# A change to a kernel

A Trainium2 kernel in raw Bass. Each change is traced through the code before it is run; then its result is given, and at the end why.

## The inputs

The reference program's inputs, by name, type and shape:

~~~text
x: float32 [384, 1024]
src: int32 [6528]
dst: int32 [6528]
edge_type_5: int32 [6528]
L0_gnn_edge_type_weights: float32 [4]
L0_gnn_wq: float32 [1024, 1024]
L0_gnn_bq: float32 [1024]
L0_gnn_wk: float32 [1024, 1024]
L0_gnn_bk: float32 [1024]
L0_gnn_wv: float32 [1024, 1024]
L0_gnn_bv: float32 [1024]
L0_gnn_wiq: float32 [1024, 1024]
L0_gnn_biq: float32 [1024]
L0_gnn_wik: float32 [1024, 1024]
L0_gnn_bik: float32 [1024]
L0_gnn_wiv: float32 [1024, 1024]
L0_gnn_biv: float32 [1024]
L0_gnn_wo: float32 [1024, 1024]
L0_gnn_bo: float32 [1024]
L0_ffn_clip_x: float32 [1]
L0_ffn_clip_down: float32 [1]
L0_ffn_w_gate: float32 [352, 1024]
L0_ffn_w_up: float32 [352, 1024]
L0_ffn_w_down: float32 [1024, 352]
~~~

## The kernel

This version passes the check below. Parts that the changes do not touch are left out, as marked.

~~~python
from contextlib import ExitStack
import concourse.bass as bass
from concourse import mybir
F32 = mybir.dt.float32
F32R = mybir.dt.float32r
BF16 = mybir.dt.bfloat16
F16 = mybir.dt.float16
I32 = mybir.dt.int32
ALU = mybir.AluOpType
ACT = mybir.ActivationFunctionType
X_AXIS = mybir.AxisListType.X
AXES = (X_AXIS, mybir.AxisListType.XY)
P = 128
N = 384
NT = N // P
C = 1024
KT = C // P
PAIRS = 8
D = 64
HC = C // 2
E = 6528
EPS = 7
EC = 8 * EPS
ONE_HOT = (7, 6)
I_F = 352
I_TILES = [(0, P), (P, P), (2 * P, I_F - 2 * P)]
IT = len(I_TILES)
RING = 4
STAGE = 2
CV, CIV, CQ, CK, CPAIR, CO = 0, 8, 16, 24, 32, 48
CHUNKS = 56
AHEAD = 2
MAGIC = 1.5 * 2.0 ** 23
NO_EDGE = -1e30
QMAX = 127.0
LN_EPS = 1e-5
SCALE = 1.0 / D ** 0.5
BIAS_V, BIAS_Q, BIAS_K, BIAS_IQ, BIAS_IK, BIAS_IV = (KT * i for i in range(6))
CODE_LOW = -108
def gnn_ffn(nc, x, weights, biases, bias_o, edge_cols, edge_rows, edge_w, clips,
            w_gate_up, w_down, key_rows, down_scale_row, out):
    with ExitStack() as ctx:
        def sb(name, shape, dt):
            return ctx.enter_context(nc.sbuf_tensor(name, shape, dt))
        def sem(name):
            return ctx.enter_context(nc.semaphore(name))
        X = sb("X", [P, NT, C], F32)
        XT = [sb(f"XT{i}", [P, KT, N], F32R) for i in range(2)]
        AT = [sb(f"AT{i}", [P, KT, N], F32R) for i in range(2)]
        QT = [sb(f"QT{i}", [P, KT, N], F32R) for i in range(2)]
# ... lines 51 to 54 left out
        PT = [[sb(f"PT{h}{i}", [P, NT, N], F32R) for i in range(2)] for h in range(2)]
        QP = [sb(f"QP{h}", [P, N], F32R) for h in range(2)]
        KH = [sb(f"KH{h}", [P, N], F32R) for h in range(2)]
        KL = [sb(f"KL{h}", [P, N], F32R) for h in range(2)]
        ROWS = [slice(h * D, h * D + D) for h in range(2)]
        VP = [sb(f"VP{i}", [P, NT, P], F32R) for i in range(2)]
        guT = sb("guT", [P, KT, 2 * I_F], BF16)
        wdT = sb("wdT", [P, IT, C], BF16)
        ident = sb("ident", [P, P], F32)
        wide = sb("wide", [P, 5 * P], BF16)
        tri = sb("tri", [P, P], BF16)
        iota = sb("iota", [P, N], F16)
# ... lines 67 to 87 left out
        PS = ctx.enter_context(nc.psum_tensor("PS", [P, 8, HC], F32))
        PROJ, TPOSE, SCORE, OUT = 0, 2, 4, 6
        ACC = 4
# ... lines 91 to 98 left out
        SM = [scratch[:, h * NT * N:(h + 1) * NT * N].rearrange("p (t n) -> p t n", t=NT) for h in range(2)]
# ... lines 100 to 112 left out
        WO, GATE, UP, DOWN, RED = (0, 4, 6), (0, 1, 2), (3, 6, 7), (0, 1, 2, 3, 6, 7), ((2, 3), (4, 5))
        def wo_chunk(c):
            if c < RING:
                return [ring[i][:, c, :] for i in range(2)]
            area, at_c = (QT, (c - RING) * C) if c < 7 else (AT, 0)
            return [area[i][:, :, :].rearrange("p k n -> p (k n)")[:, at_c:at_c + C] for i in range(2)]
        def xq_ps(b):
            return PS[:, 4 + b, :].bitcast(BF16)[:, 0:2 * N].rearrange("p (k n) -> p k n", k=2)
# ... lines 121 to 130 left out
        dve_chain = sem("dve_chain")
# ... lines 132 to 172 left out
        red_b = sem("red_b")
# ... lines 174 to 192 left out
            def __init__(self, eng, s):
                self.eng, self.sem, self.n = eng, s, 0
            def link(self, ins):
                ins.then_inc(self.sem, 1)
                self.n = self.n + 1
            def join(self):
                self.eng.wait_ge(self.sem, self.n)
            def step(self, ins):
                self.link(ins)
                self.join()
        block = ctx.enter_context(nc.Block())
        @block.sync
        def _(sp):
            def load(c, slot):
                sp.dma_start(stage[:, slot, :], weights[bass.ds(c, 1), :, :].rearrange("c p n -> p (c n)")
                             ).then_inc(stage_in[slot], 16)
            def load_ffn(i, j):
                slot = j % 2
                sp.wait_ge(ffn_q, 4 * i + (j + 1))
                buf = 2 if (i, j) == (0, 1) else slot
                if j < IT:
                    sp.dma_start(gu_in[buf], w_gate_up[bass.ds(IT * i + j, 1), :, :].rearrange(
                        "s p (b n) -> p (s b) n", b=2)
                                 ).then_inc(ffn_in[slot], 16)
                sp.dma_start(dn_in[buf], w_down[bass.ds(4 * i + j, 1), :, :].rearrange("s p n -> p (s n)")
                             ).then_inc(ffn_in[slot], 16)
# ... lines 219 to 222 left out
            def chunks(first, last):
                with sp.Fori(first // 2, last // 2) as i:
                    for j in range(2):
                        sp.wait_ge(w_low, 2 * i + (j - 1))
                        load(2 * i + j, j)
# ... lines 228 to 231 left out
            def keys_and_chunks(first, last):
                with sp.Fori(first, last) as i:
                    for j in range(2):
                        sp.wait_ge(key_used, 2 * i + (j + 1))
                        sp.dma_start(key_bc[:, j, :, :], key_rows[bass.ds((2 * i + j) * EPS, EPS), :].unsqueeze(0)
                                     .to_broadcast([P, EPS, P])).then_inc(key_in[j], 16)
                        sp.wait_ge(w_low, 2 * i + (j + 3))
                        load(2 * i + (j + 4), j)
# ... lines 240 to 260 left out
            for m in range(NT):
                for hf in range(2):
                    cs = slice(hf * HC, (hf + 1) * HC)
                    sp.wait_ge(y_out[hf], m + 1)
                    sp.dma_start(out[m * P:(m + 1) * P, cs], X[:, m, cs]).then_inc(out_done, 16)
            sp.wait_ge(out_done, 16 * 2 * NT)
        @block.gpsimd
        def _(pool):
            pool.memset(ident[:, :], 0.0).then_inc(consts, 1)
            pool.memset(wide[:, :], 0.0).then_inc(consts, 1)
            pool.memset(tri[:, :], 1.0).then_inc(consts, 1)
            pool.memset(ones[:, :], 1.0).then_inc(consts, 1)
# ... lines 273 to 276 left out
            pool.affine_select(out=ident[:, :], in_=ident[:, :], compare_op=ALU.not_equal, fill=1.0,
                               base=0, pattern=[[-1, P]], channel_multiplier=1).then_inc(consts, 1)
            pool.affine_select(out=wide[:, 2 * P:3 * P], in_=wide[:, 2 * P:3 * P], compare_op=ALU.not_equal,
                               fill=1.0, base=0, pattern=[[-1, P]], channel_multiplier=1).then_inc(consts, 1)
            pool.affine_select(out=tri[:, :], in_=tri[:, :], compare_op=ALU.is_ge,
# ... lines 282 to 285 left out
            def low(c, slot):
                pool.wait_ge(w_high, c + 1)
                pool.tensor_tensor(ring[1][:, slot, :], stage[:, slot % STAGE, :],
                                   ring[0][:, slot, :].bitcast(F32), ALU.subtract).then_inc(w_low, 1)
            for c in range(CIV):
# ... lines 291 to 294 left out
                if c >= 2:
                    m, hf = (c - 2) // 2, c % 2
                    cs = slice(hf * HC, (hf + 1) * HC)
                    pool.tensor_tensor(X[:, m, cs], X[:, m, cs], bo_bc[:, cs], ALU.add).then_inc(bo_added, 1)
            with pool.Fori(0, 6) as i:
# ... lines 300 to 303 left out
            def spare_low(c):
                pool.wait_ge(w_high, c + 1)
                high, low_part = wo_chunk(c - CO)
                pool.tensor_tensor(low_part, stage[:, c % STAGE, :], high.bitcast(F32), ALU.subtract).then_inc(w_low, 1)
            def pair_v(u):
                pool.wait_ge(o_full, 2 * u + 1)
                pool.tensor_copy(VP[0][:, :, :], V2[:, :, bass.ds(u * P, P)]).then_inc(vp_high, 1)
                pool.wait_ge(vp_high, u + 1)
                pool.sem_inc(vp_seen, 1)
                pool.tensor_tensor(VP[1][:, :, :], V2[:, :, bass.ds(u * P, P)],
                                   VP[0][:, :, :].bitcast(F32), ALU.subtract).then_inc(vp_low, 1)
# ... lines 315 to 331 left out
        def _(act):
# ... lines 333 to 344 left out
            def high(c2, c, slot):
                act.wait_ge(stage_in[slot % STAGE], 16 * (c2 + 1))
                act.wait_ge(w_used, c + 1)
                act.activation(ring[0][:, slot, :], stage[:, slot % STAGE, :], ACT.Copy).then_inc(w_high, 1)
            def spare_high(c):
                act.wait_ge(stage_in[c % STAGE], 16 * (c // 2 + 1))
                act.wait_ge(w_used, RING + (CO if c == CHUNKS - 1 else CO - 1))
                act.activation(wo_chunk(c - CO)[0], stage[:, c % STAGE, :], ACT.Copy).then_inc(w_high, 1)
            def t_take(tau, bank, dst):
                act.wait_ge(t_full, tau + 1)
                act.activation(dst, PS[:, bank, 0:N], ACT.Copy).then_inc(t_high, 1)
# ... lines 356 to 362 left out
            def early(dst, chunk0, bias0):
                with act.Fori(0, 2) as i:
                    for j in range(4):
                        high(2 * i + ((chunk0 + AHEAD + j) // 2), 4 * i + (chunk0 + AHEAD + j), (j + AHEAD) % RING)
                        act.wait_ge(w_used, 4 * i + (RING + chunk0 + j + 1))
                        act.activation(dst[0][:, bass.ds(4 * i + j, 1), :].rearrange("p k n -> p (k n)"),
                                       PS[:, PROJ + j % 2, 0:N], ACT.Identity,
                                       bias=bias[:, bass.ds(4 * i + (bias0 + j), 1)]).then_inc(proj_high, 1)
# ... lines 371 to 394 left out
            def q_high(t):
                act.wait_ge(w_used, 2 * t + (RING + CPAIR + 1))
                for h, r in enumerate(ROWS):
                    ins = act.activation(QP[h][r, :], PS[r, PROJ, 0:N], ACT.Identity,
                                         bias=bias[r, bass.ds(t + BIAS_IQ, 1)])
                ins.then_inc(proj_high, 1)
            def k_high(t):
                act.wait_ge(w_used, 2 * t + (RING + CPAIR + 2))
                for h, r in enumerate(ROWS):
                    for to in (ROWS[1 - h], r):
                        ins = act.activation(KH[h][to, :], PS[r, PROJ + 1, 0:N], ACT.Identity,
                                             bias=bias[r, bass.ds(t + BIAS_IK, 1)])
                ins.then_inc(proj_high, 1)
            def exps(p, h):
                act.wait_ge(nb_ready, 2 * p + (h + 1))
                for m in range(NT):
                    ins = act.activation(SM[h][:, m, :], SM[h][:, m, :], ACT.Exp, scale=SCALE,
                                         bias=smx[:, 1, h * NT + m:h * NT + m + 1],
                                         accum_out=smx[:, 2, h * NT + m:h * NT + m + 1])
                ins.then_inc(exp_done, 1)
            def o_take(u, h):
                r = slice(h * D, h * D + D)
                act.wait_ge(o_full, 2 * u + (h + 2))
                act.activation(XT[0][r, bass.ds(u, 1), :].rearrange("p k n -> p (k n)"), PS[r, OUT + h, 0:N],
                               ACT.Identity, bias=bias[r, bass.ds(u + BIAS_IV, 1)]).then_inc(o_high, 1)
            def probs_high(u, first, last):
                for n in range(first, last):
                    t_take(6 * u + (8 + n), TPOSE + n % 2, PT[n // NT][0][:, n % NT, :])
# ... lines 423 to 432 left out
            def pair(u, half, c, slot):
                probs_high(u, 2, 4)
                k_high(u + 1)
                probs_high(u, 4, 6)
                high(half, c, slot)
                o_take(u, 0)
                high(half, c + 1, slot + 1)
                exps(u + 1, 0)
                q_high(u + 2)
                exps(u + 1, 1)
                probs_high(u + 1, 0, 2)
                o_take(u, 1)
# ... lines 445 to 462 left out
            o_take(7, 0)
            o_take(7, 1)
            chain.step(act.activation(rs[:, 4, :], kinds[:, 0:NT], ACT.Sqrt))
            for m in range(NT):
                act.wait_ge(var_ready, NT + m + 1)
                act.activation(rs[:, 1, m:m + 1], rs[:, 0, m:m + 1], ACT.Sqrt).then_inc(root_ready, 1)
                act.activation(V2[:, m, :], X[:, m, :], ACT.Identity, bias=nmean[:, m:m + 1]).then_inc(centred, 1)
            chain.step(act.activation(rs[:, 4, :], kinds[:, 0:NT], ACT.Sigmoid))
            act.wait_ge(centred, NT)
            act.wait_ge(x_scaled, 1)
            for hf in range(2):
                for m in range(NT):
                    half = V2[:, m, hf * HC:(hf + 1) * HC]
                    act.activation(half, half, ACT.Copy, scale=rs[:, 5, m:m + 1]).then_inc(t_ready, 1)
            for k in range(KT // 2):
                act.wait_ge(xqt_full, k + 1)
                act.activation(xqT[:, 2 * k:2 * k + 2, :], xq_ps(k % 2), ACT.Copy).then_inc(xqt_evac, 1)
            act.wait_ge(scales_ready, 1)
            for i, (_, iw) in enumerate(I_TILES):
                act.wait_ge(gu_full, i + 1)
                act.activation(sig[0:iw, i, :], PS[0:iw, GATE[i], 0:N], ACT.Sigmoid,
                               scale=wsc[0:iw, 2, i:i + 1]).then_inc(sig_ready, 1)
            act.wait_ge(h_scale, 1)
            for i, (_, iw) in enumerate(I_TILES):
                act.activation(hid[0:iw, i, :], hid[0:iw, i, :], ACT.Copy,
                               scale=gmx[0:iw, 12:13]).then_inc(ht_ready, 1)
            act.wait_ge(dsbc_in, 16)
            act.activation(ds_bc, ds_bc, ACT.Copy, scale=gmx[:, 10:11]).then_inc(ds_scaled, 1)
        @block.tensor
        def _(pe):
            pe.sem_inc(w_used, RING)
            pe.sem_inc(oh_used, EPS)
            pe.sem_inc(o_full, 1)
            pe.wait_ge(consts, 10)
            for m in range(NT):
                pe.wait_ge(y_ready, m + 1)
                for k in range(KT):
                    ins = pe.transpose(PS[:, k, m * P:(m + 1) * P], V2[:, m, k * P:(k + 1) * P], ident[:, :])
                    if m == NT - 1:
                        ins.then_inc(t_full, 1)
            def passes(outs, lhs, rhs, start, stop):
                for n, (a, b) in enumerate(((0, 0), (0, 1), (1, 0))):
                    ins = pe.matmul(outs, lhs[a], rhs[b], start=start and n == 0, stop=stop and n == 2,
                                    skip_group_check=True)
                return ins
            def begin(c, a):
                pe.wait_ge(w_low, c + 1)
                if a is not None:
                    pe.wait_ge(proj_low, a + 1)
            def part(slot, bank, src, ks, after=None, turned=False):
                w = [ring[i][:, slot, :].rearrange("p (k o) -> p k o", k=KT) for i in range(2)]
                for k in ks:
                    if turned:
                        pe.wait_ge(t_low, k + 3)
                    ins = passes(PS[:, PROJ + bank, 0:N], [w[i][:, k, :] for i in range(2)],
                                 [src[i][:, k, :] for i in range(2)], k == 0, k == KT - 1)
                    if after and k < KT - 1:
                        after(k)
                return ins
            def finish(ins):
                ins.then_inc(w_used, 1)
            def project(c, a, slot, src):
                begin(c, a)
                finish(part(slot, slot % 2, src, range(KT)))
            with pe.Fori(0, 2) as i:
                for j in range(4):
                    begin(4 * i + j, 4 * i + j)
                    pe.wait_ge(t_low, j + 3)
                    finish(part(j, j % 2, XT, range(KT), turned=j == 0))
            def ffn_turn(i, j):
                pe.wait_ge(ffn_q, 4 * i + (j + 3))
                pe.wait_ge(ffn_evac, 4 * i + (j + 1))
                if j < IT:
                    iw = I_TILES[j][1]
                    for k in range(KT):
                        pe.transpose(gu_ps[:, k, 0:iw], gu_q[0:iw, k // 4, k % 4 * P:(k % 4 + 1) * P], wide[0:iw, 2 * P:2 * P + iw])
                for t, (i0, iw) in enumerate(I_TILES):
                    ins = pe.transpose(dn_ps[0:iw, t, :], dn_q[:, i0:i0 + iw], wide[:, 2 * P:3 * P])
                ins.then_inc(ffn_full, 1)
            with pe.Fori(0, 2) as i:
                for j in range(4):
                    pe.wait_ge(w_low, 4 * i + (CIV + j + 1))
                    pe.wait_ge(proj_low, 2 * j + 4)
                    w = [ring[s][:, j, :].rearrange("p (k o) -> p k o", k=2) for s in range(2)]
                    for k2 in range(2):
                        k = 2 * j + k2
                        for m in range(NT):
                            if k == 0:
                                pe.wait_ge(acc_free, NT * i + (m + 1))
                            ins = passes(PS[:, ACC + m, :], [AT[s][:, k, m * P:(m + 1) * P] for s in range(2)],
                                         [w[s][:, k2, :] for s in range(2)], k == 0, k == KT - 1)
                    ins.then_inc(w_used, 1)
                    ffn_turn(i, j)
            pe.wait_ge(acc_free, 3 * NT)
            pe.wait_ge(diag_ready, 1)
            for s in range(NT):
                pe.matmul(PS[:, ACC + s, 0:N], diag[:, :], wide[:, (2 - s) * P:(5 - s) * P], start=True, stop=False,
                          skip_group_check=True)
            def edge(e, slot):
                pe.wait_ge(oh_ready, e + 1)
                for s in range(NT):
                    ins = pe.matmul(PS[:, ACC + s, 0:N], onehot[:, slot, 0, s * P:(s + 1) * P],
                                    onehot[:, slot, 1, :], start=False, stop=False, skip_group_check=True)
                ins.then_inc(oh_used, 1)
            with pe.Fori(0, 2) as i:
                for j in range(4):
                    first = 2 * sum(ONE_HOT) * i + (sum(ONE_HOT) * (j // 2) + ONE_HOT[0] * (j % 2))
                    begin(4 * i + (CQ + j), 4 * i + (8 + j))
                    finish(part(j, j % 2, XT, range(KT), lambda k: edge(first + k, k) if k < ONE_HOT[j % 2] else None))
            for s in range(NT):
                ins = pe.matmul(PS[:, ACC + s, 0:N], wide[:, 0:P], wide[:, 0:N], start=False, stop=True,
                                skip_group_check=True)
            ins.then_inc(code_full, 1)
            with pe.Fori(0, 2) as i:
                for j in range(4):
                    project(4 * i + (CK + j), 4 * i + (16 + j), j, XT)
            pe.wait_ge(ffn_evac, 8 + 1)
            pe.transpose(PS[0:KT, TPOSE, 0:P], dsc[:, 1, :], ident[:, :]).then_inc(ds_turned, 1)
            def score(p, m):
                for h in range(2):
                    pe.wait_ge(s_free, 6 * p + (2 * m + h + 1))
                    for k in (KH, KL):
                        ins = pe.matmul(PS[:, SCORE + h, 0:N], QP[h][:, m * P:(m + 1) * P], k[h][:, :],
                                        start=k is KH, stop=k is KL)
                    ins.then_inc(s_full, 1)
            def turn_probs(u, h, m):
                if m == 0:
                    pe.wait_ge(p_ready, 2 * u + (h + 1))
                pe.wait_ge(t_low, 6 * u + (8 + 3 * h + m + 1))
                for n in range(NT):
                    ins = pe.transpose(PS[:, TPOSE + (h * NT + m) % 2, n * P:(n + 1) * P],
                                       SM[h][:, n, m * P:(m + 1) * P], ident[:, :])
                ins.then_inc(t_full, 1)
            def weigh(u, h):
                pe.wait_ge(vp_low, u + 1)
                pe.wait_ge(t_low, 6 * u + (8 + 3 * h + 3 + 2))
                pe.wait_ge(o_low, 2 * u + (h + 1))
                for m in range(NT):
                    ins = passes(PS[:, OUT + h, 0:N], [VP[s][:, m, :] for s in range(2)],
                                 [PT[h][s][:, m, :] for s in range(2)], m == 0, m == NT - 1)
                ins.then_inc(o_full, 1)
            project(32, 24, 0, QT)
            project(33, 25, 1, AT)
            begin(34, 26)
            part(2, 0, QT, range(0, 4))
            pe.wait_ge(proj_low, 26 + 2)
            score(0, 0)
            part(2, 0, QT, range(4, 6))
            score(0, 1)
            finish(part(2, 0, QT, range(6, 8)))
            score(0, 2)
            begin(35, 27)
            part(3, 1, AT, range(0, 6))
            turn_probs(0, 0, 0)
            turn_probs(0, 0, 1)
            finish(part(3, 1, AT, range(6, 8)))
            def pair(u, c0, slot0):
                a0 = 2 * u + 28
                begin(c0, a0)
                part(slot0, 0, QT, range(0, 4))
                turn_probs(u, 0, 2)
                turn_probs(u, 1, 0)
                part(slot0, 0, QT, range(4, 6))
                turn_probs(u, 1, 1)
                turn_probs(u, 1, 2)
                finish(part(slot0, 0, QT, range(6, 8)))
                weigh(u, 0)
                pe.wait_ge(proj_low, a0 + 2)
                score(u + 1, 0)
                begin(c0 + 1, a0 + 1)
                part(slot0 + 1, 1, AT, range(0, 1))
                score(u + 1, 1)
                part(slot0 + 1, 1, AT, range(1, 2))
                score(u + 1, 2)
                part(slot0 + 1, 1, AT, range(2, 6))
                weigh(u, 1)
                finish(part(slot0 + 1, 1, AT, range(6, 8)))
                turn_probs(u + 1, 0, 0)
                turn_probs(u + 1, 0, 1)
            with pe.Fori(0, 3) as i:
                for b in range(2):
                    pair(2 * i + b, 4 * i + (36 + 2 * b), 2 * b)
            def output(m, hf, j):
                w = [chunk[:, :].rearrange("p (k o) -> p k o", k=2) for chunk in wo_chunk(4 * hf + j)]
                if m == 0:
                    pe.wait_ge(w_low, CO + 4 * hf + j + 1)
                    pe.wait_ge(o_low, 4 * (j + 1) + 2)
                for k2 in range(2):
                    k = 2 * j + k2
                    ins = passes(PS[:, WO[m] + hf, :], [XT[i][:, k, m * P:(m + 1) * P] for i in range(2)],
                                 [w[i][:, k2, :] for i in range(2)], k == 0, k == KT - 1)
                if j == 3:
                    ins.then_inc(wo_full, 1)
            pe.wait_ge(proj_low, 39 + 2)
            output(0, 0, 0)
            turn_probs(6, 0, 2)
            turn_probs(6, 1, 0)
            output(0, 0, 1)
            turn_probs(6, 1, 1)
            turn_probs(6, 1, 2)
            pe.wait_ge(proj_low, 40 + 2)
            score(7, 0)
            score(7, 1)
            weigh(6, 0)
            score(7, 2)
            weigh(6, 1)
            output(0, 0, 2)
            turn_probs(7, 0, 0)
            turn_probs(7, 0, 1)
            output(0, 1, 0)
            turn_probs(7, 0, 2)
            turn_probs(7, 1, 0)
            output(0, 1, 1)
            turn_probs(7, 1, 1)
            turn_probs(7, 1, 2)
            weigh(7, 0)
            output(0, 1, 2)
            weigh(7, 1)
            for m in range(NT):
                for hf in range(2):
                    for j in range(3 if m == 0 else 0, 4):
                        output(m, hf, j)
            def reduce_max(n):
                row, all_rows = RED[n]
                for i in range(3):
                    pe.wait_ge(red_t, 3 * n + i + 1)
                    ins = pe.transpose(PS[0:1, row, i * P:(i + 1) * P], gmx[:, 4 * n + i:4 * n + i + 1], ident[:, :])
                ins.then_inc(red_b, 1)
                pe.wait_ge(red_m, n + 1)
                pe.matmul(PS[:, all_rows, 0:1], ones[:, :], gmx[0:1, 8:9], start=True, stop=True).then_inc(red_b, 1)
            reduce_max(0)
            def turn_ints(k):
                pe.wait_ge(xq_ready, k // 2 * NT + NT)
                if k >= 2:
                    pe.wait_ge(xqt_evac, k - 1)
                for k2 in range(2):
                    for m in range(NT):
                        cs = slice((k % 2 * 2 + k2) * P, (k % 2 * 2 + k2 + 1) * P)
                        ins = pe.transpose(xq_ps(k % 2)[:, k2, m * P:(m + 1) * P], xq[k // 2][:, m, cs],
                                           wide[:, 2 * P:3 * P])
                ins.then_inc(xqt_full, 1)
            for hf in range(2):
                turn_ints(2 * hf)
                turn_ints(2 * hf + 1)
                pe.wait_ge(xqt_evac, 2 * hf + 2)
                for g in range(2):
                    for i, (i0, iw) in enumerate(I_TILES):
                        for k in range(4 * hf, 4 * hf + 4):
                            ins = pe.matmul(PS[0:iw, (GATE, UP)[g][i], 0:N], guT[:, k, g * I_F + i0:g * I_F + i0 + iw],
                                            xqT[:, k, :], start=(k == 0), stop=(k == KT - 1), skip_group_check=True)
                        if hf == 1:
                            ins.then_inc(gu_full, 1)
            reduce_max(1)
            for t in range(2 * NT):
                m, hf = t // 2, t % 2
                for i, (_, iw) in enumerate(I_TILES):
                    if t == 0:
                        pe.wait_ge(hq_ready, i + 1)
                    ins = pe.matmul(PS[:, DOWN[t], :], hq[0:iw, i, m * P:(m + 1) * P],
                                    wdT[0:iw, i, hf * HC:(hf + 1) * HC], start=(i == 0), stop=(i == IT - 1))
                ins.then_inc(d_full, 1)
        @block.vector
        def _(dve):
            chain = Chain(dve, dve_chain)
            dve.sem_inc(t_low, 2)
            dve.sem_inc(proj_low, 2)
            dve.sem_inc(acc_free, NT)
            dve.sem_inc(key_used, 2)
            dve.sem_inc(ffn_q, 2)
            dve.sem_inc(ffn_evac, 1)
            dve.sem_inc(s_free, 2)
            dve.sem_inc(o_low, 2)
            def moments(m):
                for g in range(2):
                    chain.link(dve.bn_stats(stats[:, m, g, :], X[:, m, g * HC:(g + 1) * HC]))
                chain.join()
                chain.step(dve.bn_aggr(mv[:, m, :], stats[:, m, :, :].rearrange("p a b -> p (a b)")))
                dve.tensor_scalar(rs[:, 0, m:m + 1], mv[:, m, 1:2], LN_EPS, None, ALU.add).then_inc(var_ready, 1)
            def norm(n, m):
                v, root, inv, two = (rs[:, c, m:m + 1] for c in range(4))
                dve.wait_ge(root_ready, NT * n + m + 1)
                chain.step(dve.reciprocal(inv, root))
                chain.step(dve.scalar_tensor_tensor(two, inv, v, root, ALU.mult, ALU.add))
                chain.step(dve.tensor_scalar(two, two, 0.5, None, ALU.mult))
                chain.step(dve.reciprocal(inv, two))
                dve.tensor_scalar(V2[:, m, :], X[:, m, :], mv[:, m, 0:1], inv,
                                  ALU.subtract, ALU.mult).then_inc(y_ready, 1)
            for m in range(NT):
                dve.wait_ge(x_in[m], 16)
                moments(m)
                if m:
                    norm(0, m - 1)
            norm(0, NT - 1)
            dve.wait_ge(edges_in, 2 * 16)
            dve.scalar_tensor_tensor(key_row[:, :], edge_row[:, 0, :], float(N), edge_row[:, 1, :],
                                     ALU.mult, ALU.add).then_inc(keys_made, 1)
            def t_rest(tau, bank, high, low):
                dve.wait_ge(t_high, tau + 1)
                dve.tensor_tensor(low, PS[:, bank, 0:N], high.bitcast(F32), ALU.subtract).then_inc(t_low, 1)
            for k in range(KT):
                t_rest(k, k, XT[0][:, k, :], XT[1][:, k, :])
            SRC, DST, KEY, TYP, NEG, VAL = range(6)
            chain.link(dve.tensor_copy(ecol[:, SRC, :], edges[:, 0, :]))
            chain.link(dve.tensor_copy(ecol[:, DST, :], edges[:, 1, :]))
            chain.step(dve.tensor_scalar(ecol[:, TYP, :], edges[:, 2, :], 4.0, -1.0, ALU.min, ALU.add))
            chain.link(dve.scalar_tensor_tensor(ecol[:, KEY, :], ecol[:, SRC, :], float(N), ecol[:, DST, :],
                                                ALU.mult, ALU.add))
            chain.step(dve.tensor_scalar(ecol[:, NEG, :], ecol[:, TYP, :], 0.0, 4.0, ALU.is_lt, ALU.mult))
            chain.step(dve.tensor_tensor(ecol[:, TYP, :], ecol[:, TYP, :], ecol[:, NEG, :], ALU.add))
            chain.step(dve.tensor_scalar(ecol[:, TYP, :], ecol[:, TYP, :], 0.25, 1.0, ALU.mult, ALU.add))
            dve.wait_ge(consts, 10)
            chain.step(dve.tensor_scalar(code_e[:, :], code_e[:, :], 23, None, ALU.logical_shift_left))
            chain.link(dve.tensor_tensor(ecol[:, VAL, :], ecol[:, TYP, :], code_e[:, :].bitcast(F32), ALU.mult))
            chain.link(dve.tensor_copy(iota[:, :], iota_i))
            chain.link(dve.memset(gmx[:, 4:4 + IT], 0.0))
            dve.tensor_scalar(diag[:, :], ident[:, :], 1.75 * 2.0 ** (CODE_LOW - 4), None,
                              ALU.mult).then_inc(diag_ready, 1)
            for h in range(2):
                chain.link(dve.memset(KL[h][ROWS[1 - h], :].bitcast(F32), 0.0))
            def tile_low(a, k, b, dst, col):
                dve.wait_ge(proj_high, a + 1)
                at_k = [dst[s][:, bass.ds(k, 1), :].rearrange("p k n -> p (k n)") for s in range(2)]
                dve.scalar_tensor_tensor(at_k[1], PS[:, PROJ + b, 0:N], bias[:, bass.ds(col, 1)],
                                         at_k[0].bitcast(F32), ALU.add, ALU.subtract).then_inc(proj_low, 1)
            dve.wait_ge(small_in, 3 * 16)
            def to_ints(both, turned):
                for src, _, sc, col in both:
                    chain.link(dve.tensor_reduce(sc[:, 0, col], src, AXES[len(src.shape) - 2], ALU.max, apply_absolute_value=True))
                chain.join()
                for _, _, sc, col in both:
                    chain.link(dve.tensor_scalar(sc[:, 1, col], sc[:, 0, col], 1.0 / QMAX, None, ALU.mult))
                chain.join()
                for _, _, sc, col in both:
                    chain.link(dve.reciprocal(sc[:, 2, col], sc[:, 1, col]))
                chain.join()
                for src, _, sc, col in both:
                    chain.link(dve.tensor_scalar(src, src, sc[:, 2, col], MAGIC, ALU.mult, ALU.add))
                chain.join()
                dve.wait_ge(ffn_evac, turned)
                for src, q, _, _ in both:
                    ins = dve.tensor_scalar(q, src, MAGIC, None, ALU.subtract)
                ins.then_inc(ffn_q, 1)
            def later_edge(s, b, n):
                dve.wait_ge(key_in[b], n)
                cols = bass.ds(s * EPS, EPS) if not isinstance(s, int) else slice(s * EPS, (s + 1) * EPS)
                dve.wait_ge(key_used, s + 2)
                chain.step(dve.tensor_tensor(same[:, :, :], key_bc[:, b, :, :],
                                             ecol[:, KEY, cols].unsqueeze(2).to_broadcast([P, EPS, P]),
                                             ALU.is_equal))
                chain.step(dve.tensor_tensor(same[:, :, :], same[:, :, :],
                                             tri[:, :].unsqueeze(1).to_broadcast([P, EPS, P]), ALU.mult))
                dve.tensor_reduce(dup[:, cols], same[:, :, :], X_AXIS, ALU.max).then_inc(key_used, 1)
            def ffn_step(i, j):
                dve.wait_ge(ffn_in[j % 2], [64 * i + 32, 48 * i + 32, 64 * i + 64, 48 * i + 48][j])
                buf = 2 if (i, j) == (0, 1) else j % 2
                gu = [(gu_in[buf], gu_q, wsc, bass.ds(IT * i + j, 1))] if j < IT else []
                to_ints(gu + [(dn_in[buf], dn_q, dsc, bass.ds(4 * i + j, 1))], 4 * i + (j + 1))
            base = chain.n
            with dve.Fori(0, 3) as i:
                for b in range(2):
                    chain.n = 4 * i + (base + 2 * b)
                    tile_low(2 * i + b, 2 * i + b, b, AT, 2 * i + (BIAS_V + b))
                    later_edge(2 * i + b, b, 16 * i + 16)
            chain.n = base + 12
            tile_low(6, 6, 0, AT, BIAS_V + 6)
            later_edge(6, 0, 4 * 16)
            ffn_step(0, 0)
            tile_low(7, 7, 1, AT, BIAS_V + 7)
            ffn_step(0, 1)
            later_edge(7, 1, 4 * 16)
            dve.wait_ge(key_used, 8 + 2)
            chain.step(dve.tensor_scalar(dup[:, :], dup[:, :], -1.0, 1.0, ALU.mult, ALU.add))
            chain.step(dve.tensor_tensor(ecol[:, VAL, :], ecol[:, VAL, :], dup[:, :], ALU.mult))
            for s in range(2, 8):
                ffn_step(s // 4, s % 4)
            dve.wait_ge(ffn_full, 8)
            def one_hot(first, before, n):
                for s in range(n):
                    e = first + s
                    dve.wait_ge(oh_used, before + (min(s, ONE_HOT[1] - 1) + 1 + EPS))
                    dve.tensor_scalar(onehot[:, s, 0, :], iota[:, :], ecol[:, SRC, bass.ds(e, 1)],
                                      ecol[:, VAL, bass.ds(e, 1)], ALU.is_equal, ALU.mult)
                    dve.tensor_scalar(onehot[:, s, 1, :], iota[:, :], ecol[:, DST, bass.ds(e, 1)],
                                      None, ALU.is_equal).then_inc(oh_ready, 1)
            def q_tile(s, b):
                tile_low(s + 8, s, b, QT, s + BIAS_Q)
            ROUND = sum(ONE_HOT)
            one_hot(0, -EPS, ONE_HOT[0])
            with dve.Fori(0, 3) as i:
                one_hot(ROUND * i + ONE_HOT[0], ROUND * i, ONE_HOT[1])
                q_tile(2 * i, 0)
                one_hot(ROUND * i + ROUND, ROUND * i + ONE_HOT[0], ONE_HOT[0])
                q_tile(2 * i + 1, 1)
            one_hot(3 * ROUND + ONE_HOT[0], 3 * ROUND, ONE_HOT[1])
            q_tile(6, 0)
            q_tile(7, 1)
            dve.wait_ge(soft_in, 2)
            chain.step(dve.scalar_tensor_tensor(ew[:, 4, :], ew[:, 0, :], 0.0, ew[:, 3, :], ALU.max, ALU.add))
            chain.step(dve.tensor_scalar(ew[:, 5, :], ew[:, 4, :], 1.0 / SCALE, None, ALU.mult))
            chain.step(dve.tensor_scalar(clip[:, 2, :], clip[:, 1, :], 1.0, None, ALU.add))
            chain.step(dve.reciprocal(clip[:, 3, :], clip[:, 2, :]))
            chain.step(dve.tensor_scalar(clip[:, 2, :], clip[:, 3, :], 1.0 / QMAX, None, ALU.mult))
            code = PS[:, ACC:ACC + NT, 0:N]
            dve.wait_ge(code_full, 1)
            kind = SM[0].bitcast(I32)
            chain.step(dve.tensor_scalar(kind, code.bitcast(I32), 21, 3, ALU.logical_shift_right, ALU.bitwise_and))
            chain.step(dve.tensor_scalar(mask, code, 0.0, NO_EDGE, ALU.is_equal, ALU.mult))
            base = chain.n
            with dve.Fori(0, 4) as w:
                chain.n = 2 * w + base
                tile_low(2 * w + 16, 2 * w, 0, AT, 2 * w + BIAS_K)
                chain.step(dve.tensor_scalar(SM[1], kind, kinds[:, bass.ds(w, 1)], ew[:, 5, bass.ds(w, 1)],
                                             ALU.is_equal, ALU.mult))
                tile_low(2 * w + 17, 2 * w + 1, 1, AT, 2 * w + (BIAS_K + 1))
                chain.step(dve.tensor_tensor(mask, mask, SM[1], ALU.add))
            chain.n = base + 8
            dve.wait_ge(ds_turned, 1)
            dve.tensor_copy(ds_row[:, :], PS[0:KT, TPOSE, 0:P]).then_inc(ds_made, 1)
            def q_low(t):
                dve.wait_ge(proj_high, 2 * t + 25)
                for h, r in enumerate(ROWS):
                    ins = dve.scalar_tensor_tensor(QP[h][ROWS[1 - h], :], PS[r, PROJ, 0:N],
                                                   bias[r, bass.ds(t + BIAS_IQ, 1)],
                                                   QP[h][r, :].bitcast(F32), ALU.add, ALU.subtract)
                ins.then_inc(proj_low, 1)
            def k_low(t):
                dve.wait_ge(proj_high, 2 * t + 26)
                for h, r in enumerate(ROWS):
                    ins = dve.scalar_tensor_tensor(KL[h][r, :], PS[r, PROJ + 1, 0:N], bias[r, bass.ds(t + BIAS_IK, 1)],
                                                   KH[h][r, :].bitcast(F32), ALU.add, ALU.subtract)
                ins.then_inc(proj_low, 1)
            def masked(p, m):
                for h in range(2):
                    dve.wait_ge(s_full, 6 * p + (2 * m + h + 1))
                    dve.sem_inc(s_seen, 1)
                    dve.tensor_tensor_reduce(SM[h][:, m, :], PS[:, SCORE + h, 0:N], mask[:, m, :], 1.0, -3e38,
                                             ALU.add, ALU.max, smx[:, 0, h * NT + m:h * NT + m + 1]
                                             ).then_inc(s_free, 1)
            def negate(p):
                dve.wait_ge(s_free, 6 * p + (6 + 2))
                for h in range(2):
                    hs = slice(h * NT, (h + 1) * NT)
                    dve.tensor_scalar(smx[:, 1, hs], smx[:, 0, hs], -SCALE, None, ALU.mult).then_inc(nb_ready, 1)
            def normalise(p, h):
                hs = slice(h * NT, (h + 1) * NT)
                dve.wait_ge(exp_done, 2 * p + (h + 1))
                chain.step(dve.reciprocal(smx[:, 3, hs], smx[:, 2, hs]))
                for m in range(NT):
                    ins = dve.tensor_scalar(SM[h][:, m, :], SM[h][:, m, :], smx[:, 3, h * NT + m:h * NT + m + 1],
                                            None, ALU.mult)
                ins.then_inc(p_ready, 1)
            def o_rest(u, h):
                r = slice(h * D, h * D + D)
                at_u = [XT[s][r, bass.ds(u, 1), :].rearrange("p k n -> p (k n)") for s in range(2)]
                dve.wait_ge(o_high, 2 * u + (h + 1))
                dve.scalar_tensor_tensor(at_u[1], PS[r, OUT + h, 0:N], bias[r, bass.ds(u + BIAS_IV, 1)],
                                         at_u[0].bitcast(F32), ALU.add, ALU.subtract).then_inc(o_low, 1)
# ... lines 920 to 928 left out
            def probs_low(u, first, last):
                for n in range(first, last):
                    t_rest(6 * u + (8 + n), TPOSE + n % 2, PT[n // NT][0][:, n % NT, :], PT[n // NT][1][:, n % NT, :])
            probs_low(0, 0, 2)
            def pair(u, proj=True):
                probs_low(u, 2, 4)
                k_low(u + 1)
# ... lines 936 to 957 left out
            def greatest(n):
                row, all_rows = RED[n]
                dve.wait_ge(red_b, 2 * n + 1)
                dve.tensor_reduce(gmx[0:1, 8:9], PS[0:1, row, 0:3 * P], X_AXIS, ALU.max).then_inc(red_m, 1)
                dve.wait_ge(red_b, 2 * n + 2)
                chain.step(dve.tensor_tensor(gmx[:, 9 + n:10 + n], PS[:, all_rows, 0:1], clip[:, 2, n:n + 1], ALU.mult))
            most, least, over, under = (smx[:, c, :] for c in range(4))
            for m in range(NT):
                mean, inv = mv[:, m, 0:1], rs[:, 2, m:m + 1]
                for hf in range(2):
                    t = 2 * m + hf
                    cs = slice(hf * HC, (hf + 1) * HC)
                    dve.wait_ge(wo_full, t + 1)
                    dve.sem_inc(s_seen, 1)
                    chain.step(dve.tensor_tensor_reduce(X[:, m, cs], PS[:, WO[m] + hf, :], X[:, m, cs], 1.0, -3e38,
                                                        ALU.add, ALU.max, most[:, t:t + 1]))
                    chain.link(dve.bn_stats(stats[:, m, hf, :], X[:, m, cs]))
                    if t < 2 * NT - 1:
                        chain.link(dve.tensor_reduce(least[:, t:t + 1], X[:, m, cs], X_AXIS, ALU.min))
# ... lines 977 to 999 left out
            def round_off(src, dst):
                chain.step(dve.tensor_scalar(src, src, QMAX, -QMAX - 1.0, ALU.min, ALU.max))
                return dve.tensor_scalar(dst, src, MAGIC, MAGIC, ALU.add, ALU.subtract)
            for hf in range(2):
                for m in range(NT):
                    dve.wait_ge(t_ready, NT * hf + m + 1)
                    round_off(V2[:, m, hf * HC:(hf + 1) * HC], xq[hf][:, m, :]).then_inc(xq_ready, 1)
            for i, (_, iw) in enumerate(I_TILES):
                sg, ht = sig[0:iw, i, :], hid[0:iw, i, :]
# ... lines 1009 to 1012 left out
            for i, (_, iw) in enumerate(I_TILES):
                ht = hid[0:iw, i, :]
                dve.wait_ge(gu_full, IT + i + 1)
                chain.step(dve.scalar_tensor_tensor(ht, PS[0:iw, UP[i], 0:N], wsc[0:iw, 2, IT + i:IT + i + 1], ht,
                                                    ALU.mult, ALU.mult))
                dve.tensor_reduce(gmx[0:iw, 4 + i:5 + i], ht, X_AXIS, ALU.max, apply_absolute_value=True
                                  ).then_inc(red_t, 1)
            greatest(1)
# ... lines 1021 to 1033 left out
NAMES = ["x", "weights", "biases", "bias_o", "edge_cols", "edge_rows", "edge_w", "clips",
# ... lines 1035 to 1039 left out
    def tiles(w):
        return np.asarray(w).reshape(KT, P, KT, P).transpose(0, 3, 2, 1).reshape(KT, P, C)
    def halves(w):
        return np.asarray(w).reshape(2, HC, 4, 2, P).transpose(0, 2, 4, 3, 1).reshape(8, P, C)
# ... lines 1044 to 1062 left out
def kernel(**inputs):
# ... lines 1064 to 1068 left out
    args = [nc.dram_tensor(f"in_{n}", arrays[f"in_{n}"].shape, mybir.dt.from_np(arrays[f"in_{n}"].dtype),
                           kind="ExternalInput").ap() for n in NAMES]
    key_rows = nc.dram_tensor("key_rows", (EC, P), F32, kind="Internal").ap()
    down_scale_row = nc.dram_tensor("down_scale_row", (C,), F32, kind="Internal").ap()
    out = nc.dram_tensor("out", (N, C), F32, kind="ExternalOutput").ap()
# ... lines 1074 to 1077 left out
~~~

## The check

Each version is built for the chip and then run in the instruction-level simulator with its race detector on. The run must end, and the outputs must be finite and agree with the reference within bounds. A version can fail by a data race, a semaphore race, a deadlock, NaN or inf, wrong values, a read of memory that it has not written, or a refusal by the build. The simulator fills memory that was never written with NaN and refuses most reads of bytes that still belong to an earlier tile.

## Change 1, to the kernel above

~~~diff
--- before.py
+++ after.py
@@ -660,10 +660,10 @@
             output(0, 0, 1)
             turn_probs(6, 1, 1)
             turn_probs(6, 1, 2)
+            weigh(6, 0)
             pe.wait_ge(proj_low, 40 + 2)
             score(7, 0)
             score(7, 1)
-            weigh(6, 0)
             score(7, 2)
             weigh(6, 1)
             output(0, 0, 2)
@@ -678,19 +678,28 @@
             weigh(7, 0)
             output(0, 1, 2)
             weigh(7, 1)
-            for m in range(NT):
+            output(1, 0, 0)
+            output(0, 0, 3)
+            output(0, 1, 3)
+            for m in range(1, NT):
                 for hf in range(2):
-                    for j in range(3 if m == 0 else 0, 4):
+                    for j in range(1 if (m, hf) == (1, 0) else 0, 4):
                         output(m, hf, j)
+            def keep_clock(n):
+                for _ in range(n):
+                    pe.matmul(PS[:, 0, 0:N], wide[:, 0:P], wide[:, 0:N], start=True, stop=True)
             def reduce_max(n):
                 row, all_rows = RED[n]
                 for i in range(3):
                     pe.wait_ge(red_t, 3 * n + i + 1)
                     ins = pe.transpose(PS[0:1, row, i * P:(i + 1) * P], gmx[:, 4 * n + i:4 * n + i + 1], ident[:, :])
+                    if n == 1 and i < 2:
+                        keep_clock(2)
                 ins.then_inc(red_b, 1)
                 pe.wait_ge(red_m, n + 1)
                 pe.matmul(PS[:, all_rows, 0:1], ones[:, :], gmx[0:1, 8:9], start=True, stop=True).then_inc(red_b, 1)
             reduce_max(0)
+            keep_clock(14)
             def turn_ints(k):
                 pe.wait_ge(xq_ready, k // 2 * NT + NT)
                 if k >= 2:
@@ -713,6 +722,7 @@
                         if hf == 1:
                             ins.then_inc(gu_full, 1)
             reduce_max(1)
+            keep_clock(8)
             for t in range(2 * NT):
                 m, hf = t // 2, t % 2
                 for i, (_, iw) in enumerate(I_TILES):
~~~

### Trace

1. The diff, hunk by hunk.
- Hunk 1: `weigh(6, 0)` moves ahead of `pe.wait_ge(proj_low, 40 + 2)`, `score(7, 0)` and `score(7, 1)`. Touches bank OUT+0 = 6, banks SCORE 4 and 5, `VP`, `PT[0]`, semaphores `vp_low`, `t_low`, `o_low`, `o_full`, `s_free`.
- Hunk 2a: `output(1, 0, 0)` now comes before `output(0, 0, 3)` and `output(0, 1, 3)`; the loop runs from m = 1 and skips (1, 0, 0). Touches banks WO[1] = 4, 0, 1, `XT`, `wo_chunk(0)`, `w_low`, `o_low`, `wo_full`.
- Hunk 2b: new `keep_clock(n)`, matmuls into `PS[:, 0, 0:N]` from `wide`, no wait and no increment. Called twice in `reduce_max(1)`, and with 14 after `reduce_max(0)`.
- Hunk 3: `keep_clock(8)` after `reduce_max(1)`, bank 0.

2. Hunk 1, the waits of `weigh(6, 0)`: `vp_low` ≥ 7, `t_low` ≥ 36 + 13 = 49, `o_low` ≥ 13.
- `t_low` starts at 2 and gains one per tau, so 49 needs tau 0 to 46. Tau 46 is `turn_probs(6, 0, 2)`, issued earlier.
- `vp_low` ≥ 7 comes from `pair_v(6)`, which waits `o_full` ≥ 13: 1 + 12 after `weigh(5, 1)`, issued in the loop.
- `o_low` starts at 2; 13 needs 11 `o_rest` calls, up to `o_rest(5, 0)`.
- Can the earlier position deadlock? The new order (turns, `weigh(u, 0)`, `proj_low` wait, `score`) is that of the PE `pair`. None of the three producers waits on `s_full`. The ACT and DVE tails for u = 6 (lines 445 to 462, 936 to 957) are left out; the printed lines form no cycle.

3. Hunk 1, the wait it no longer follows. `weigh` touches `VP`, `PT` and bank 6, while `proj_low` ≥ 42 guards `QP`, `KH`, `KL`; that wait still precedes `score(7, 0)`. Bank 6 was last read by `o_rest(5, 0)`, which `o_low` ≥ 13 covers. `o_full` still counts 14 for (6, 0) and 15 for (6, 1).

4. Hunk 2a, `output(1, 0, 0)` writes bank 4, the score bank of h = 0. Has `masked(7, 2)` finished reading it? `turn_probs(7, 0, 0)` waits `p_ready` ≥ 15, from `normalise(7, 0)`, behind `exp_done`, `nb_ready` and `negate(7)`, whose wait is `s_free` ≥ 50 = 2 + 48 masked reads. Bank 4 is free.
- With m = 1 the two waits are skipped. It reads `XT[:, 0:2]` and chunk 0; `output(0, 0, 0)` already waited `w_low` ≥ 49 and `o_low` ≥ 6 (2 + 4 rests, u = 0 and 1).
- k == 0 carries `start`; the matmuls in between go to banks 0 and 1, so the written-bits of bank 4 stay set for j = 1 to 3.
- `wo_full` order stays (0,0), (0,1), (1,0), (1,1), (2,0), (2,1), matching `t + 1`. Every (m, hf, j) is issued once.

5. `keep_clock` operands. `wide[:, 0:P]` and `wide[:, 0:N]` are BF16 in SBUF, set by Pool before `pe.wait_ge(consts, 10)`. The output is 384 fp32 columns, inside one 512-column bank. Both are legal.

6. `keep_clock(14)` after `reduce_max(0)`. Bank 0 last held WO[0] + 0, read by DVE at t = 0 under `chain.step`, whose join precedes `greatest(0)` on DVE. PE waits `red_m` ≥ 1 from `greatest(0)` before the 14 matmuls, so that read is complete. The next real writer is GATE[0] with `start=(k == 0)`; the Trainium skill, PSUM — Partial Sum Buffer, states that matmuls start and complete in program order. RED[0] uses banks 2 and 3. This call is clean.

7. `keep_clock(2)` in `reduce_max(1)`, i = 0. Bank 0 is GATE[0]. Its printed reader is ACT: `act.activation(sig[0:iw, i, :], PS[0:iw, GATE[i], 0:N], ACT.Sigmoid, ...).then_inc(sig_ready, 1)`. A DVE reader may lie in lines 1009 to 1012, which are left out.
- PE waits `red_t` ≥ 3 + 0 + 1 = 4. That increment is the `tensor_reduce` on `ht` for i = 0 in the second DVE loop, which starts after the whole first loop (`sg, ht = sig[...], hid[...]`) for i = 0, 1, 2.
- Is the sigmoid read of bank 0 ordered ahead of this? The first loop takes `sg`, so it depends on `sig_ready`; its wait is among the unprinted lines. The second loop multiplies `ht` by its existing contents, and runs `chain.step`, whose join waits for `chain.n` linked DVE instructions, before the `red_t` increment. So `red_t` ≥ 4 follows whatever produced `hid[:, 0]`, which is the product that consumes GATE[0]. The exact wait cannot be quoted; the printed lines show no gap.
- The gate result is therefore no longer needed when it is overwritten. For i = 1, `red_t` ≥ 5 is later still.

8. Do the dummies disturb the reduction? RED[1] = (4, 5). The transposes write `PS[0:1, 4, i*P:(i+1)*P]`; `start=True` on bank 0 clears bits of bank 0 only. DVE meanwhile reads UP banks 3, 6, 7, and ACT at most GATE banks 1, 2 once bank 0 is done. No shared bank. `ins` still names the transpose, because `keep_clock` assigns nothing, so `ins.then_inc(red_b, 1)` sits on the i = 2 transpose, with no dummy after it. `red_b` counts 3 then 4, as `greatest(1)` expects.

9. `keep_clock(8)` after `reduce_max(1)`. PE has waited `red_t` ≥ 6 and `red_m` ≥ 2. DVE reads bank 5 at this time, ACT touches SBUF only (`hid`, `ds_bc`). DOWN[0] = 0 is written next with `start=(i == 0)` over all 128 partitions and 512 columns, in program order after the dummies, and its reader follows `d_full`. No dummy value survives; no wait was removed here.

10. Weighing. No added instruction changes a semaphore count, no space is added, and every reordered call keeps the waits for its operands. The riskiest new access is the `keep_clock(2)` write into bank 0 while it holds GATE[0]; the line closing it is `pe.wait_ge(red_t, 3 * n + i + 1)`, backed by the `chain.step` before the `red_t` increment, with one link in unprinted lines. Second is the moved `weigh(6, 0)`, whose producers show no dependence on the scores. Should anything fail, a bank-0 race is likeliest, then a deadlock. The forecast is a pass.

Verdict before the run: it passes the check (chance of passing: 82 in 100).

### Result

The version passed the check.

## Why change 1 passed

A near version failed with a data race:

~~~text
PsumBankConflict: PSUM bank conflict (core 0): DVE READ(PS) and the earlier PE WRITE(PS) both use PSUM bank 5, partitions 0-31, and nothing orders them: the earlier instruction is PE instruction #1999 and engine DVE is only synchronized with PE instructions through #1991.
Prior Instruction I-2991 :  PE Matmult out=[dt.float32@PS_set+2688:[[4096, 128], [1, 384]]] in=[dt.bfloat16@wide_set+128:[[640, 128], [1, 384]], dt.bfloat16@wide_set:[[640, 128], [1, 128]]] start_tensor_calc=True stop_tensor_calc=True tile_size=(128, 128) tile_position=(0, 0) 
[cut]
~~~

From that version to this one:

~~~diff
--- before.py
+++ after.py
@@ -686,4 +686,7 @@
                     for j in range(1 if (m, hf) == (1, 0) else 0, 4):
                         output(m, hf, j)
+            def keep_clock(n):
+                for _ in range(n):
+                    pe.matmul(PS[:, 0, 0:N], wide[:, 0:P], wide[:, 0:N], start=True, stop=True)
             def reduce_max(n):
                 row, all_rows = RED[n]
@@ -691,10 +694,9 @@
                     pe.wait_ge(red_t, 3 * n + i + 1)
                     ins = pe.transpose(PS[0:1, row, i * P:(i + 1) * P], gmx[:, 4 * n + i:4 * n + i + 1], ident[:, :])
+                    if n == 1 and i < 2:
+                        keep_clock(2)
                 ins.then_inc(red_b, 1)
                 pe.wait_ge(red_m, n + 1)
                 pe.matmul(PS[:, all_rows, 0:1], ones[:, :], gmx[0:1, 8:9], start=True, stop=True).then_inc(red_b, 1)
-            def keep_clock(n):
-                for _ in range(n):
-                    pe.matmul(PS[:, RED[1][1], P:P + N], wide[:, 0:P], wide[:, P:P + N], start=True, stop=True)
             reduce_max(0)
             keep_clock(14)
@@ -720,5 +722,4 @@
                         if hf == 1:
                             ins.then_inc(gu_full, 1)
-            keep_clock(6)
             reduce_max(1)
             keep_clock(8)
~~~

`keep_clock` matmuls carry no wait and no increment, so they are safe only in a bank that no other engine touches at that time. The Trainium skill, PSUM — Partial Sum Buffer, gives the rule: two engines collide per bank × quadrant, even on disjoint columns. The message agrees with it.

The near version wrote `PS[:, RED[1][1], P:P + N]`: bank 5, offset 5 × 512 + 128 = 2688, as in I-2991. DVE was synchronized through #1991 and the write was #1999, eight later, which matches `keep_clock(8)` after the `red_b` matmul of `reduce_max(1)`. The message does not name the reader; it is likely the read of `PS[:, all_rows, 0:1]` in `greatest(1)`, which waits only for `red_b` ≥ 4. Column 0 against columns 128 to 511 did not separate them.

That read also stands in the passing version, where the dummies go to `PS[:, 0, 0:N]` and the last write to bank 5 is the matmul that `red_b` covers. Bank 0 is idle at each call: `red_m` ≥ 1 follows the `WO[0]` read, and `pe.wait_ge(red_t, 3 * n + i + 1)` follows the `GATE[0]` reads, through a link that is not printed. The next real writers open with `start`, in matmul program order. The chip was not run.

The trace in hindsight. Step 9 decided it: "DVE reads bank 5 at this time" while `keep_clock(8)` writes bank 0, which is the separation that the near version lacked. Step 10 ranked step 7's `keep_clock(2)` as riskiest instead.

Steps resting on left-out lines include step 2 (ACT and DVE tails), step 6 (where `greatest(0)` is called), step 7 (the `sig_ready` wait), step 9 (the `d_full` reader). The pass settles, for the simulator only, that the moved `weigh(6, 0)` does not deadlock and that the `GATE[0]` reads are ordered before the dummies. The race and deadlock that step 10 named as possible did not appear in the passing run.

To carry over. When filler matmuls without semaphores are added, list every PSUM bank with an ACT or DVE read or write that nothing orders before or after them, and check the target by bank and quadrant, not by column range.
